# A change to a kernel

A Trainium2 kernel in raw Bass. Each change is traced through the code before it is run; then its result is given, and at the end why.

## The inputs

From the reference program:

~~~python
kernel_name = 'mk_adaln_d2_jaxref_r8_4b4669'
~~~

The reference program's inputs, by name, type and shape:

~~~text
L0_attn_x: float32 [16, 256, 128]
L0_attn_w_q: float32 [128, 1024]
L0_attn_w_kv: float32 [128, 1024]
L0_attn_w_o: float32 [1024, 128]
L0_attn_k_weights: float32 [1, 16, 1, 64]
L0_ffn_norm_weight: float32 [128]
L0_ffn_router_w: float32 [8, 128]
L0_ffn_router_b: float32 [8]
L0_ffn_fc1_w: float32 [8, 512, 128]
L0_ffn_fc1_b: float32 [8, 512]
L0_ffn_fc2_w: float32 [8, 128, 512]
L0_ffn_fc2_b: float32 [8, 128]
L0_c: float32 [16, 128]
L0_wmod: float32 [128, 768]
L1_attn_Wq: float32 [8, 16, 128, 64]
L1_attn_bq: float32 [8, 16, 64]
L1_attn_Wk: float32 [8, 16, 128, 64]
L1_attn_bk: float32 [8, 16, 64]
L1_attn_Wv: float32 [8, 16, 128, 64]
L1_attn_bv: float32 [8, 16, 64]
L1_attn_Wo: float32 [8, 1024, 128]
L1_attn_bo: float32 [8, 128]
L1_attn_ln1_s: float32 [8, 128]
L1_attn_ln1_b: float32 [8, 128]
L1_attn_W1: float32 [8, 128, 512]
L1_attn_b1: float32 [8, 512]
L1_attn_W2: float32 [8, 512, 128]
L1_attn_b2: float32 [8, 128]
L1_attn_ln2_s: float32 [8, 128]
L1_attn_ln2_b: float32 [8, 128]
L1_ffn_Wg: float32 [128, 8]
L1_ffn_We: float32 [8, 128, 128]
L1_ffn_be: float32 [8, 128]
L1_c: float32 [16, 128]
L1_wmod: float32 [128, 768]
~~~

## The kernel

This version passes the check below. Parts that the changes do not touch are left out, as marked.

~~~python
from contextlib import ExitStack
import numpy as np
import concourse.bass as bass
from concourse import mybir
F32 = mybir.dt.float32
F32R = mybir.dt.float32r
BF16 = mybir.dt.bfloat16
I32 = mybir.dt.int32
U32 = mybir.dt.uint32
ALU = mybir.AluOpType
ACT = mybir.ActivationFunctionType
AX = mybir.AxisListType
P = 128
BATCH, SEQ, D = 16, 256, 128
# ... lines 15 to 19 left out
LAYERS = 8
FF = 512
NF = FF // P
EXPERTS = 8
CAP = TOKENS // EXPERTS
MASKED = -1.0e6
MOD_EPS = 1e-5
SA, CA, GA, SB, CB, GB = range(6)
# ... lines 28 to 52 left out
        sb = lambda n, s, t=F32: ctx.enter_context(nc.sbuf_tensor(n, s, t))
# ... lines 54 to 133 left out
def causal_attention_phase(nc, sem, d, g):
    with ExitStack() as ctx:
        sb = lambda n, s, t=F32: ctx.enter_context(nc.sbuf_tensor(n, s, t))
        ps = lambda n, s: ctx.enter_context(nc.psum_tensor(n, s, F32))
# ... lines 138 to 183 left out
        def live(j, k):
            return not isinstance(j, int) or 0 <= 2 * PAIRS * j + k < UNITS
# ... lines 186 to 204 left out
        def _(act):
# ... lines 206 to 208 left out
            def drain_q(j, k):
                act.wait_ge(c["qkv_filled"], unit(j, k) + 2)
                if unit(0, k) >= PAIRS or not isinstance(j, int) or j:
# ... lines 212 to 217 left out
            def modulate(j, k):
                b = image(j, k)
                act.wait_ge(c["h_filled"], b + 2)
                act.activation(h[:].rearrange("p (i t) -> p i t", i=QT), spare, ACT.Identity,
                               bias=g["mod"][:, 0, SA, bass.ds(b, 1)], scale=g["mod"][:, 0, CA, bass.ds(b, 1)]).then_inc(c["h_ready"], 1)
# ... lines 223 to 225 left out
            def exponentials(j, k):
                s, at = k % 4, k % PAIRS
                act.wait_ge(c["negmax_ready"], unit(j, k) + 2)
                for head in range(2):
                    act.activation(probs[:, s, head, 0:P], pair[k % 2][:, head, 0:P], ACT.Exp, bias=negmax[:, at, head:head + 1],
                                   accum_out=sums[:, s, 0, head:head + 1])
                    last = act.activation(probs[:, s, head, P:384], pair[k % 2][:, head, P:384], ACT.Exp,
                                          bias=negmax[:, at, 2 + head:3 + head], accum_out=sums[:, s, 1, head:head + 1])
# ... lines 234 to 258 left out
        def _(dve):
            for k in range(2):
                dve.wait_ge(w_split_hi, k + 1)
                dve.tensor_tensor(w_lo[:, k, :], w_raw[:, k, :], w_hi[:, k, :].bitcast(F32), ALU.subtract).then_inc(w_split_lo, 1)
            def drain_kv(j, k):
                dve.wait_ge(c["q_drained"], unit(j, k) + 2)
                if unit(0, k) >= PAIRS or not isinstance(j, int) or j:
# ... lines 266 to 276 left out
            def normalise(j, k):
                b = image(j, k)
                dve.wait_ge(c["rstd_ready"], b + 2)
                for i in range(QT):
                    dve.tensor_scalar(xn[:, i, :], g["x"][:, bass.ds(b * QT + i, 1), :], moments[:, i, 0:1], rstd[:, i, :],
                                      ALU.subtract, ALU.mult).then_inc(c["xn_ready"], 1)
            def split_h(j, k):
# ... lines 284 to 287 left out
                dve.tensor_tensor(h_lo[:, s, :], h[:], h_hi[:, s, :].bitcast(F32), ALU.subtract).then_inc(c["h_split"], 1)
# ... lines 289 to 329 left out
        def _(pe):
# ... lines 331 to 336 left out
            def fill_qkv(j, k):
# ... lines 338 to 340 left out
                if chunk == 6 and (not isinstance(b, int) or b >= 1):
                    pe.wait_ge(c["o_ready"], b + 1)
                if not isinstance(u, int) or u >= 1:
# ... lines 344 to 346 left out
            def turn_kv(j, k):
                u, b, chunk = unit(j, k), image(j, k), k % PAIRS
                pe.wait_ge(c["kv_drained"], u + 2)
                if not isinstance(u, int) or u >= 1:
                    pe.wait_ge(c["kvtok_drained"], u + 1)
                if not isinstance(u, int) or u >= 5:
                    pe.wait_ge(c["y_t_ready"], u - 3)
                if chunk == 3 and (not isinstance(b, int) or b < BATCH - 1):
                    pe.wait_ge(c["h_ready"], b + 3)
                if chunk == 7 and (not isinstance(b, int) or b >= 1):
# ... lines 357 to 360 left out
            def turn_probs(j, k):
                u, s = unit(j, k), k % 4
                pe.wait_ge(c["norm_ready"], u + 2)
                for head in range(2):
                    if not isinstance(u, int) or u >= 1:
# ... lines 366 to 369 left out
            def values(j, k):
# ... lines 371 to 373 left out
                if not isinstance(u, int) or u >= 1:
                    pe.wait_ge(c["y_t_ready"], u + 1)
                pe.wait_ge(c["kvtok_drained"], u + (6 if live(j, k + 4) else 2))
                if at == 6 and (not isinstance(b, int) or b + 2 < BATCH):
                    pe.wait_ge(c["h_ready"], b + 4)
                if at == 2 and (not isinstance(b, int) or b >= 1):
# ... lines 380 to 389 left out
            def turn_x(j, k):
                b = image(j, k)
                pe.wait_ge(c["xn_ready"], QT * b + QT + 1)
                if not isinstance(b, int) or b >= 1:
# ... lines 394 to 415 left out
            def logits(j, k):
# ... lines 417 to 419 left out
                if not isinstance(u, int) or u >= 2:
# ... lines 421 to 451 left out
def router_phase(nc, sem, d, g):
    with ExitStack() as ctx:
        sb = lambda n, s, t=F32: ctx.enter_context(nc.sbuf_tensor(n, s, t))
        ps = lambda n, s: ctx.enter_context(nc.psum_tensor(n, s, F32))
# ... lines 456 to 474 left out
        w_in, b_in, w_ready, bn_done, stats_ready, var_ready, rstd_ready = (
            sem("r_" + n) for n in "w_in b_in w_ready bn_done stats_ready var_ready rstd_ready".split())
# ... lines 477 to 504 left out
        def _(act):
            def modulate(n, s):
                act.wait_ge(c["x_turned"], n + 2)
                for k in range(2):
                    cols = slice(k * SEQ, (k + 1) * SEQ)
                    act.activation(h_t[:, s, cols], turned_x[s][:, cols], ACT.Identity, bias=g["mod"][:, 0, SB, bass.ds(2 * n + k, 1)],
# ... lines 511 to 524 left out
        def _(dve):
            dve.wait_ge(w_in, 32)
            dve.tensor_scalar(router_w[:], router_w[:], g["norm_w"][:, 0:1], None, ALU.mult).then_inc(w_ready, 1)
            tile_moments(dve, g["x"], stats, moments, bn_done, stats_ready)
            def normalise(n, s):
                for i in range(GT):
                    dve.tensor_scalar(xn[:, s, i, :], g["x"][:, bass.ds(n * GT + i, 1), :], moments[:, bass.ds(n * GT + i, 1), 0:1],
                                      rstd[:, bass.ds(n * GT + i, 1)], ALU.subtract, ALU.mult).then_inc(c["xn_ready"], 1)
# ... lines 533 to 550 left out
        def _(pe):
# ... lines 552 to 569 left out
            pe.wait_ge(w_ready, 1)
            turn_x(0, 0)
            paired_turns(pe, TURNS, turn)
def choose_and_run_experts_phase(nc, sem, d, g):
    with ExitStack() as ctx:
        sb = lambda n, s, t=F32: ctx.enter_context(nc.sbuf_tensor(n, s, t))
        ps = lambda n, s: ctx.enter_context(nc.psum_tensor(n, s, F32))
# ... lines 577 to 584 left out
        BC = LAYERS * CH // P
# ... lines 586 to 590 left out
        before = sb("s_before", [P, P], BF16)
# ... lines 592 to 625 left out
        bias = sb("e_bias", [P, 2, BC])
# ... lines 627 to 630 left out
        w2 = sb("e_w2", [P, EXPERTS, NF, D])
        b1 = sb("e_b1", [P, EXPERTS, NF])
# ... lines 633 to 638 left out
        hid = sb("e_hid", [P, 2, NF, CAP])
# ... lines 640 to 654 left out
        names = ("zeroed cleared small_in w1_in w2_in w1_scaled w1_hi_ready w1_split x_turned xe_hi_ready xe_split h_filled h_ready "
# ... lines 656 to 660 left out
        def _(sp):
            flat = lambda b: b.rearrange("l (a c) -> (l a) c", c=BC)
            sp.dma_start(bias[:, 0, :], flat(d["bk"])).then_inc(bias_in, 16)
            sp.dma_start(bias[:, 1, :], flat(d["bq"])).then_inc(bias_in, 16)
            sp.dma_start(b1[:], d["fc1_b"]).then_inc(c["small_in"], 16)
            sp.dma_start(b2[:], d["fc2_b"].partition_broadcast(P)).then_inc(c["small_in"], 16)
            for e in range(0, EXPERTS, 2):
                sp.dma_start(w1_raw[:, e:e + 2, :], d["fc1_w"][:, e:e + 2, :]).then_inc(c["w1_in"], 16)
                sp.dma_start(w2[:, e:e + 2, :, :], d["fc2_w"][:, e:e + 2, :, :]).then_inc(c["w2_in"], 16)
# ... lines 670 to 728 left out
        def _(act):
# ... lines 730 to 732 left out
            for e in range(EXPERTS):
                s = e % 2
                act.wait_ge(c["w1_scaled"], e + 1)
                act.activation(w1_hi[:, s, :], w1[:, s, :], ACT.Copy).then_inc(c["w1_hi_ready"], 1)
# ... lines 737 to 740 left out
                for j in range(NF):
                    act.wait_ge(c["h_filled"], NF * e + j + 1)
                    act.activation(hid[:, s, j, :], h_ps[j % 2][:], ACT.Gelu, bias=b1[:, e, j:j + 1]).then_inc(c["h_ready"], 1)
        @block.vector
        def _(dve):
# ... lines 746 to 749 left out
            dve.tensor_tensor(shifted[:], prob[:], top[:].unsqueeze(1).broadcast_to(ET), ALU.subtract).then_inc(sub_done, 1)
# ... lines 751 to 797 left out
            dve.tensor_tensor(limit[:, 1:2], limit[:, 0:1], count_ps[:, 1:2], ALU.subtract).then_inc(step, 1)
# ... lines 799 to 807 left out
            dve.tensor_tensor(rest[0][:], prob[:], part[0][:], ALU.subtract).then_inc(parted, 1)
# ... lines 809 to 813 left out
            dve.tensor_tensor(rest[1][:], rest[0][:], part[1][:], ALU.subtract).then_inc(parted, 1)
# ... lines 815 to 825 left out
            dve.tensor_tensor(in_block[:], from_block[:, 0:QB, :], from_block[:, 1:QB + 1, :], ALU.subtract).then_inc(step, 1)
# ... lines 827 to 850 left out
            def split_biases():
                dve.wait_ge(bias_in, 32)
                dve.tensor_scalar(bias[:], bias[:], 1.0, None, ALU.add).then_inc(split_step, 1)
                dve.wait_ge(split_step, 1)
                dve.tensor_copy(bias_part[0][:], bias[:]).then_inc(split_step, 1)
                dve.wait_ge(split_step, 2)
                dve.tensor_tensor(bias_rest[0][:], bias[:], bias_part[0][:], ALU.subtract).then_inc(split_step, 1)
# ... lines 858 to 860 left out
                dve.tensor_tensor(bias_rest[1][:], bias_rest[0][:], bias_part[1][:], ALU.subtract).then_inc(split_step, 1)
                dve.wait_ge(split_step, 5)
                dve.tensor_copy(bias_part[2][:], bias_rest[1][:]).then_inc(split_step, 1)
            def split_weights(e):
                s = e % 2
                dve.wait_ge(c["w1_in"], 16 * (e // 2) + 16)
                if e >= 2:
                    dve.wait_ge(c["h_filled"], NF * (e - 1))
                dve.tensor_scalar(w1[:, s, :], w1_raw[:, e, :], g["norm_w"][:, 0:1], None, ALU.mult).then_inc(c["w1_scaled"], 1)
                dve.wait_ge(c["w1_hi_ready"], e + 1)
                dve.tensor_tensor(w1_lo[:, s, :], w1[:, s, :], w1_hi[:, s, :].bitcast(F32), ALU.subtract).then_inc(c["w1_split"], 1)
            def split_rows(e):
                s = e % 2
                dve.wait_ge(c["xe_hi_ready"], e + 1)
                dve.tensor_tensor(xe_lo[:, s, :], turned[:], xe_hi[:, s, :].bitcast(F32), ALU.subtract).then_inc(c["xe_split"], 1)
# ... lines 876 to 931 left out
        def _(pe):
# ... lines 933 to 970 left out
            def first_feed_forward(e):
# ... lines 972 to 974 left out
                for j in range(NF):
                    bank, cols = h_ps[j % 2], slice(j * P, (j + 1) * P)
                    if NF * e + j >= 2:
                        pe.wait_ge(c["h_ready"], NF * e + j - 1)
# ... lines 979 to 981 left out
            def second_feed_forward(e):
                s = e % 2
                pe.wait_ge(c["w2_in"], 16 * (e // 2) + 16)
                pe.wait_ge(c["h_ready"], NF * (e + 1))
                if e:
                    pe.wait_ge(c["ye_ready"], e)
                for b in range(QB):
                    for j in range(NF):
                        last = pe.matmul(y_ps[:, b, :], hid[:, s, j, b * P:(b + 1) * P], w2[:, e, j, :],
                                         start=(j == 0), stop=(j == NF - 1))
# ... lines 992 to 1017 left out
        sb = lambda n, s, t=F32: ctx.enter_context(nc.sbuf_tensor(n, s, t))
# ... lines 1019 to 1058 left out
def stack_entry_phase(nc, sem, d, g):
    with ExitStack() as ctx:
        sb = lambda n, s, t=F32: ctx.enter_context(nc.sbuf_tensor(n, s, t))
        ps = lambda n, s: ctx.enter_context(nc.psum_tensor(n, s, F32))
# ... lines 1063 to 1067 left out
        rstd = sb("n_rstd", [P, TILES])
        xn = sb("n_xn", [P, 2, GT, D])
        turned_x = [ps(f"n_turned_x{i}", [P, GT * P]) for i in range(2)]
        xn_ready, x_turned, state_t_ready = (sem("n_" + n) for n in "xn_ready x_turned state_t_ready".split())
        bn_done, stats_ready, var_ready, rstd_ready = (
            sem("n_" + n) for n in "bn_done stats_ready var_ready rstd_ready".split())
        block = ctx.enter_context(nc.Block())
        @block.gpsimd
        def _(pool):
            tile_rstd(pool, g, moments, var_eps, rstd, stats_ready, var_ready, rstd_ready)
        @block.scalar
        def _(act):
            for n in range(TURNS):
                act.wait_ge(x_turned, n + 1)
                for k in range(2):
                    cols = slice(k * SEQ, (k + 1) * SEQ)
                    last = act.activation(g["state_t"][:, n, cols], turned_x[n % 2][:, cols], ACT.Identity,
                                          bias=g["mod"][:, 1, SA, 2 * n + k:2 * n + k + 1],
                                          scale=g["mod"][:, 1, CA, 2 * n + k:2 * n + k + 1])
                last.then_inc(state_t_ready, 1)
            act.wait_ge(state_t_ready, TURNS)
        @block.vector
        def _(dve):
            tile_moments(dve, g["x"], stats, moments, bn_done, stats_ready)
            for n in range(TURNS):
                dve.wait_ge(rstd_ready, n + 1)
                if n >= 2:
                    dve.wait_ge(x_turned, n - 1)
                for i in range(GT):
                    t = n * GT + i
                    dve.tensor_scalar(xn[:, n % 2, i, :], g["x"][:, t, :], moments[:, t, 0:1], rstd[:, t:t + 1],
                                      ALU.subtract, ALU.mult).then_inc(xn_ready, 1)
        @block.tensor
        def _(pe):
            for n in range(TURNS):
                pe.wait_ge(xn_ready, GT * n + GT)
                if n >= 2:
                    pe.wait_ge(state_t_ready, n - 1)
                for i in range(GT):
                    last = pe.transpose(turned_x[n % 2][:, i * P:(i + 1) * P], xn[:, n % 2, i, :], g["ident"][:])
                last.then_inc(x_turned, 1)
def stack_phase(nc, sem, d, g):
    UNIT = 4 * P
    UNITS = LAYERS * (TOKENS // UNIT)
    PER = TOKENS // UNIT
    LN_EPS, Z_EPS, LEAST_SUM = 1e-6, 1e-6, 1e-30
    with ExitStack() as ctx:
        sb = lambda n, s, t=F32: ctx.enter_context(nc.sbuf_tensor(n, s, t))
        ps = lambda n, s: ctx.enter_context(nc.psum_tensor(n, s, F32))
        raw_w = sb("t_raw_w", [P, 3, CH])
        raw_o = sb("t_raw_o", [P, NC, D])
        raw_1 = sb("t_raw_1", [P, FF])
        raw_2 = sb("t_raw_2", [P, NF, D])
        raw_b = sb("t_raw_b", [P, 4, P], BF16)
        w_hi = sb("t_w_hi", [P, 3, CH], F32R)
        w_lo = sb("t_w_lo", [P, 3, CH], F32R)
# ... lines 1124 to 1130 stand in the diff
        params = sb("t_params", [P, LAYERS, 10])
        bv_all = sb("t_bv_all", [P, LAYERS, NC])
        x_hi = sb("t_x_hi", [P, 2, UNIT], F32R)
        x_lo = sb("t_x_lo", [P, 2, UNIT], F32R)
        exp_k = sb("t_exp_k", [P, 2 * UNIT])
        exp_q = sb("t_exp_q", [P, 2 * UNIT])
        feat_k = sb("t_feat_k", [P, 2, 2 * UNIT])
        feat_q = sb("t_feat_q", [P, 2, NC, UNIT])
        sum_k = sb("t_sum_k", [P, 2, 2, NC])
        sum_kv = sb("t_sum_kv", [P, 2, 2, NC])
        z_scale = sb("t_z_scale", [P, 2, 2, NC])
        kv_bias = sb("t_kv_bias", [P, 2, NC])
        kv_all = sb("t_kv_all", [P, 2, NC])
        least = sb("t_least", [P, 2, NC])
        inv_sum = sb("t_inv_sum", [P, 2, NC])
        neg_mean = sb("t_neg_mean", [P, 2, 2, NC])
        junk = sb("t_junk", [P, 2, SEQ])
        recip = sb("t_recip", [P, 2, 2 * UNIT])
        y1 = sb("t_y1", [P, UNIT])
# ... lines 1150 to 1156 stand in the diff
        stats = sb("t_stats", [P, 2, 4, 6])
        moments = sb("t_moments", [P, 2, 4, 2])
        var_eps = sb("t_var_eps", [P, 2, 4, 1])
        rstd = sb("t_rstd", [P, 2, 4, 1])
        k_ps = ps("t_k_ps", [P, 2 * UNIT])
        q_ps = ps("t_q_ps", [P, 2 * UNIT])
        v_ps = ps("t_v_ps", [P, UNIT])
        o_ps = ps("t_o_ps", [P, UNIT])
        m0 = ps("t_m0", [P, UNIT])
# ... lines 1166 to 1174 stand in the diff
        block = ctx.enter_context(nc.Block())
        layer_of = lambda u: u >> 3
        place_of = lambda u: u & 7
        KV_STEPS = 4
        def run(eng, step):
            for t in range(4):
                step(t, t)
            with eng.Fori(0, LAYERS - 1) as layer:
                for i in range(4, 12):
                    step(layer * PER + i, 4 + i, closing=layer + 1 if i == 7 else None, opening=layer + 1 if i == 8 else None)
            for t in range(UNITS - 4, UNITS + 4):
                step(t, t)
        def active(at, lag):
            return 0 <= at - lag < UNITS
        def layer_in_range(u):
            layer = layer_of(u)
            if not isinstance(layer, int):
                layer = nc.s_assert_within(layer, 0, LAYERS - 1, skip_runtime_bounds_check_because="units end at 63")
            return layer
        @block.sync
        def _(sp):
            start_counters(sp, c.values())
            sp.sem_inc(c["state_t_ready"], PER)
            sp.dma_start(params[:], d["params"]).then_inc(const_in, 16)
            sp.dma_start(bv_all[:], d["bv"]).then_inc(const_in, 16)
            sp.wait_ge(zeroed, 6)
            with sp.Fori(0, LAYERS) as n:
                once, thrice = sp.snap(n + 1), sp.snap(3 * n + 1)
                sp.wait_ge(c["w_ready"], thrice)
                sp.sem_inc(free_seen, 1)
                sp.dma_start(raw_w[:, 0, :], d["wk"][bass.ds(n, 1), :, :].rearrange("a p c -> (a p) c")).then_inc(c["raw_w_in"], 16)
                sp.dma_start(raw_w[:, 1, :], d["wq"][bass.ds(n, 1), :, :].rearrange("a p c -> (a p) c")).then_inc(c["raw_w_in"], 16)
                sp.dma_start(raw_w[:, 2, :], d["wv"][bass.ds(n, 1), :, :].rearrange("a p c -> (a p) c")).then_inc(c["raw_w_in"], 16)
                sp.wait_ge(c["b3_ready"], once)
                sp.sem_inc(free_seen, 1)
                for kind in range(2):
                    for half in range(2):
                        row = 32 * (2 * kind + half)
                        sp.dma_start(raw_b[row:row + 3, :, :],
                                     g["bias_dram"][:, kind, bass.ds(n, 1), :]
                                     .rearrange("p a (q h c) -> (p a) q h c", h=2, c=P)[:, :, half, :]).then_inc(c["raw_b_in"], 16)
                sp.wait_ge(c["wo_ready"], once)
                sp.sem_inc(free_seen, 1)
                sp.dma_start(raw_o[:], d["wo"][bass.ds(n, 1), :, :, :].rearrange("a p k c -> (a p) k c")).then_inc(c["raw_o_in"], 16)
                sp.wait_ge(c["w1_ready"], once)
                sp.sem_inc(free_seen, 1)
                sp.dma_start(raw_1[:], d["w1"][bass.ds(n, 1), :, :].rearrange("a p c -> (a p) c")).then_inc(c["raw_1_in"], 16)
                sp.wait_ge(c["w2_ready"], once)
                sp.sem_inc(free_seen, 1)
                sp.dma_start(raw_2[:], d["w2"][bass.ds(n, 1), :, :, :].rearrange("a p k c -> (a p) k c")).then_inc(c["raw_2_in"], 16)
        @block.tensor
        def _(pe):
            pe.wait_ge(zeroed, 6)
            ident = g["ident"][:]
            def biases(t, q):
                pe.wait_ge(c["k_ready"], 4 * t + q + 1)
                pe.wait_ge(c["q_ready"], 4 * t + q + 1)
                for kind, out in ((0, k_ps), (1, q_ps)):
                    for half in range(2):
                        rows = slice(32 * (2 * kind + half), 32 * (2 * kind + half) + 3)
                        pe.matmul(out[:, half * UNIT:(half + 1) * UNIT], b3[rows, q, :], ones_b[rows, :],
                                  start=True, stop=False, skip_group_check=True)
            def three_pass(out, kind, chunk, s, first):
                cols = slice(chunk * P, (chunk + 1) * P)
                pe.matmul(out, w_hi[:, kind, cols], x_hi[:, s, :], start=first, stop=False, skip_group_check=True)
                pe.matmul(out, w_hi[:, kind, cols], x_lo[:, s, :], start=False, stop=False, skip_group_check=True)
                return pe.matmul(out, w_lo[:, kind, cols], x_hi[:, s, :], start=False, stop=True, skip_group_check=True)
            def keys(t, s, q):
                for half in range(2):
                    last = three_pass(k_ps[:, half * UNIT:(half + 1) * UNIT], 0, 2 * q + half, s, False)
                last.then_inc(c["k_filled"], 1)
            def queries(t, s, q):
                for half in range(2):
                    last = three_pass(q_ps[:, half * UNIT:(half + 1) * UNIT], 1, 2 * q + half, s, False)
                last.then_inc(c["q_filled"], 1)
            def values(t, s, q, half):
                pe.wait_ge(c["v_drained"], 8 * t + 2 * q + half + 1)
                three_pass(v_ps[:], 2, 2 * q + half, s, True).then_inc(c["v_filled"], 1)
            def project(u, s, q):
                pe.wait_ge(c["att_ready"], 4 * u + q + 2)
                if q == 0:
                    pe.wait_ge(c["y1_ready"], u + 1)
                    pe.wait_ge(c["wo_ready"], layer_of(u) + 2)
                for chunk in (2 * q, 2 * q + 1):
                    last = pe.matmul(o_ps[:], wo[:, chunk, :], feat_q[:, s, chunk, :], start=(chunk == 0), stop=(chunk == NC - 1),
                                     skip_group_check=True)
                last.then_inc(c["o_filled"], 1)
            def first_feed_forward(u, j):
                bank, cols = (m1, m0)[j % 2], slice(j * P, (j + 1) * P)
                if j == 0:
                    pe.wait_ge(c["x1_split"], u + 2)
                    pe.wait_ge(c["w1_ready"], layer_of(u) + 2)
                else:
                    pe.wait_ge(c["hid_ready"], 4 * u + max(j, 1))
                pe.matmul(bank[:], w1_hi[:, cols], x1_hi[:], start=True, stop=False)
                pe.matmul(bank[:], w1_hi[:, cols], x1_lo[:], start=False, stop=False)
                pe.matmul(bank[:], w1_lo[:, cols], x1_hi[:], start=False, stop=True).then_inc(c["w1_filled"], 1)
            def second_feed_forward(u, follows):
                pe.wait_ge(c["hid_ready"], 4 * u + 5)
                pe.wait_ge(c["w2_ready"], layer_of(u) + 2)
# ... lines 1275 to 1281 stand in the diff
                    last = pe.transpose(bank[:, i * P:(i + 1) * P], y[:, i * P:(i + 1) * P], ident)
                last.then_inc(turned, 1)
            def step(t, at, closing=None, opening=None):
                s, r = at % 2, 1 - at % 2
                A, B, C, Dn, E = (active(at, k) for k in range(5))
                if C:
                    project(t - 2, s, 1)
                if Dn:
                    pe.wait_ge(c["n1_ready"], 4 * (t - 3) + 5)
                    turn(m1, y1, c["n1_turned"])
                if A:
                    pe.wait_ge(c["b3_ready"], layer_of(t) + 2)
                    biases(t, 0)
                    pe.wait_ge(c["x_split"], t + 2)
                    pe.wait_ge(c["w_ready"], 3 * layer_of(t) + 3)
                    queries(t, s, 0)
                    keys(t, s, 0)
                if B:
                    values(t - 1, r, 3, 0)
                if Dn:
                    first_feed_forward(t - 3, 0)
                if C:
                    project(t - 2, s, 2)
                    project(t - 2, s, 3)
                if B:
                    values(t - 1, r, 3, 1)
                if Dn:
                    if E:
                        pe.wait_ge(c["y2_ready"], t - 4 + 2)
                    first_feed_forward(t - 3, 1)
                if A:
                    biases(t, 1)
                    pe.wait_ge(c["w_ready"], 3 * layer_of(t) + 4)
                    values(t, s, 0, 0)
                    keys(t, s, 1)
                    queries(t, s, 1)
                if Dn:
                    first_feed_forward(t - 3, 2)
                if A:
                    values(t, s, 0, 1)
                if Dn:
                    first_feed_forward(t - 3, 3)
                if B:
                    project(t - 1, r, 0)
                if E:
                    pe.wait_ge(c["z2_ready"], t - 4 + 2)
                    if Dn:
                        pe.wait_ge(c["hid_ready"], 4 * (t - 3) + 5)
                    turn(m0, y2, c["z2_turned"])
                if A:
                    values(t, s, 1, 0)
                    biases(t, 2)
                    queries(t, s, 2)
                if C:
                    pe.wait_ge(c["z1_ready"], t - 2 + 2)
                    if Dn:
                        pe.wait_ge(c["hid_ready"], 4 * (t - 3) + 4)
                    turn(m1, y1, c["z1_turned"])
                if A:
                    keys(t, s, 2)
                if E:
                    pe.wait_ge(c["n2_ready"], 4 * (t - 4) + 5)
                    turn(m0, y2, c["n2_turned"])
                if A:
                    values(t, s, 1, 1)
                if Dn:
                    second_feed_forward(t - 3, E)
                if A:
                    values(t, s, 2, 0)
                    biases(t, 3)
                    keys(t, s, 3)
                    queries(t, s, 3)
                    values(t, s, 2, 1)
            run(pe, step)
        @block.scalar
        def _(act):
            act.wait_ge(const_in, 32)
            def param(u, k):
                return params[:, bass.ds(layer_in_range(u), 1), k]
            def split_x(t, s):
                act.wait_ge(c["state_t_ready"], t + 2)
                if not isinstance(t, int) or t >= 2:
                    act.wait_ge(c["v_filled"], 8 * (t - 2) + 9)
# ... lines 1365 to 1371 stand in the diff
            def exp_keys(t, q):
                act.wait_ge(c["k_filled"], 4 * t + q + 2)
                act.activation(exp_k[:], k_ps[:], ACT.Exp, bias=-1.0).then_inc(c["k_exp"], 1)
            def exp_queries(t, q):
                act.wait_ge(c["q_filled"], 4 * t + q + 2)
                act.activation(exp_q[:], q_ps[:], ACT.Exp, bias=-1.0).then_inc(c["q_exp"], 1)
            def log_z(u, s, q):
                if q == 0:
                    act.wait_ge(c["scale_ready"], u + 2)
                act.wait_ge(c["att_ready"], 4 * u + q)
                for k in range(2):
                    for n in range(2):
                        chunk, cols = 2 * q + k, slice(n * SEQ, (n + 1) * SEQ)
                        last = act.activation(recip[:, q % 2, k * UNIT + n * SEQ:k * UNIT + (n + 1) * SEQ],
                                              feat_q[:, s, chunk, cols], ACT.Ln, bias=1.0,
                                              scale=z_scale[:, s, n, chunk:chunk + 1])
                last.then_inc(c["ln_ready"], 1)
            def exp_z(u, q):
                act.wait_ge(c["ln_ready"], 4 * u + q + 2)
                act.activation(recip[:, q % 2, :], recip[:, q % 2, :], ACT.Exp, scale=-1.0).then_inc(c["recip_ready"], 1)
            def step(t, at, closing=None, opening=None):
                s, r = at % 2, 1 - at % 2
                A, B, C, Dn, E = (active(at, k) for k in range(5))
                if at == 0:
                    act.preload_act_table_set("natural_log_exp_and_others")
                    for k in range(3):
                        swap(0, k)
                    split_x(0, 0)
                if Dn:
                    act.wait_ge(c["n1_turned"], t - 3 + 2)
                    act.activation(x1[:, r, :], m1[:], ACT.Identity, bias=param(t - 3, 7), scale=param(t - 3, 6)).then_inc(c["x1_ready"], 1)
                if C:
                    exp_z(t - 2, 2)
                if A:
                    exp_queries(t, 0)
                if C:
                    exp_z(t - 2, 3)
                if B:
                    log_z(t - 1, r, 0)
                if A:
                    exp_keys(t, 0)
                if E:
                    act.wait_ge(c["w2_filled"], t - 4 + 2)
                    act.activation(y2[:], m0[:], ACT.Gelu_apprx_tanh, bias=param(t - 4, 5)).then_inc(c["y2_ready"], 1)
                if Dn:
                    first_gelu(t - 3, 0)
                if C:
                    act.wait_ge(c["o_filled"], 4 * (t - 2) + 5)
                    act.activation(y1[:], o_ps[:], ACT.Gelu_apprx_tanh, bias=param(t - 2, 0)).then_inc(c["y1_ready"], 1)
                if opening is not None:
                    act.wait_ge(c["v_filled"], 8 * (t - 1) + 9)
                    swap(opening, 2)
                if Dn:
                    first_gelu(t - 3, 1)
                if A or B:
                    act.preload_act_table_set("natural_log_exp_and_others")
                if B:
# ... lines 1429 to 1432 left out
                if Dn:
# ... lines 1434 to 1442 left out
                if E:
                    act.wait_ge(c["n2_turned"], t - 4 + 2)
                    act.activation(g["state_t"][:, bass.ds(place_of(t - 4), 1), :], m0[:].unsqueeze(1), ACT.Identity,
                                   bias=param(t - 4, 9), scale=param(t - 4, 8)).then_inc(c["state_t_ready"], 1)
# ... lines 1447 to 1463 left out
        def _(dve):
            dve.wait_ge(const_in, 32)
            dve.wait_ge(zeroed, 6)
            def swap_bias(layer):
                dve.wait_ge(c["raw_b_in"], 64 * layer + 65)
                dve.tensor_copy(b3[:], raw_b[:]).then_inc(c["b3_ready"], 1)
            def swap(layer, k):
                dve.wait_ge(c["w_hi_ready"], 3 * layer + k + 2)
                dve.tensor_tensor(w_lo[:, k, :], raw_w[:, k, :], w_hi[:, k, :].bitcast(F32), ALU.subtract).then_inc(c["w_ready"], 1)
            def feature_k(t, s, q):
                dve.wait_ge(c["k_exp"], 4 * t + q + 2)
                if not isinstance(t, int) or 4 * t + q >= 1:
                    dve.wait_ge(c["v_drained"], 8 * t + 2 * q - 1)
                for k in range(2):
                    for n in range(2):
                        cols = slice(k * UNIT + n * SEQ, k * UNIT + (n + 1) * SEQ)
# ... lines 1480 to 1482 left out
            def values(t, s, q, k):
# ... lines 1484 to 1486 left out
                for n in range(2):
                    last = dve.tensor_tensor_reduce(junk[:, n, :], v_ps[:, n * SEQ:(n + 1) * SEQ],
                                                    feat_k[:, q % 2, k * UNIT + n * SEQ:k * UNIT + (n + 1) * SEQ], 1.0, 0.0,
# ... lines 1490 to 1510 left out
            def attention(u, s, q):
# ... lines 1512 to 1514 left out
                for k in range(2):
                    for n in range(2):
                        chunk, cols = 2 * q + k, slice(n * SEQ, (n + 1) * SEQ)
                        last = dve.tensor_scalar(feat_q[:, s, chunk, cols], recip[:, q % 2, k * UNIT + n * SEQ:k * UNIT + (n + 1) * SEQ],
# ... lines 1519 to 1528 left out
            def normalise(u, j, bank, out, rstd_ready, ready):
                dve.wait_ge(rstd_ready, u + 2)
                for i in range(4):
                    dve.tensor_scalar(out[:, i * P:(i + 1) * P], bank[:, i * P:(i + 1) * P], moments[:, j, i, 0:1], rstd[:, j, i, :],
                                      ALU.subtract, ALU.mult).then_inc(ready, 1)
            def step(t, at, closing=None, opening=None):
                s, r = at % 2, 1 - at % 2
                A, B, C, Dn, E = (active(at, k) for k in range(5))
# ... lines 1537 to 1544 left out
                if Dn:
                    normalise(t - 3, 0, m1, y1, c["rstd1_ready"], c["n1_ready"])
# ... lines 1547 to 1556 left out
                if Dn:
                    dve.wait_ge(c["x1_ready"], t - 3 + 2)
                    dve.tensor_copy(x1_hi[:], x1[:, r, :]).then_inc(c["x1_hi_ready"], 1)
# ... lines 1560 to 1568 left out
                if B:
                    values(t - 1, r, 3, 1)
                if E:
                    dve.wait_ge(c["y2_ready"], t - 4 + 2)
                    dve.tensor_tensor(y2[:], y2[:], x1[:, s, :], ALU.add).then_inc(c["z2_ready"], 1)
                if B:
                    finish_sums(t - 1, r)
                if opening is not None:
                    swap(opening, 2)
                if A:
                    values(t, s, 0, 0)
                if B:
                    attention(t - 1, r, 0)
                if A:
                    feature_k(t, s, 1)
                    values(t, s, 0, 1)
                    feature_q(t, s, 1)
                if E:
                    layernorm_stats(t - 4, 1, m0, c["z2_turned"], c["bn2_done"], c["stats2_ready"])
                if C:
                    dve.wait_ge(c["y1_ready"], t - 2 + 2)
                    dve.tensor_tensor(y1[:].unsqueeze(1), y1[:].unsqueeze(1), g["state_t"][:, bass.ds(place_of(t - 2), 1), :],
                                      ALU.add).then_inc(c["z1_ready"], 1)
                if A:
                    values(t, s, 1, 0)
                if E:
                    normalise(t - 4, 1, m0, y2, c["rstd2_ready"], c["n2_ready"])
                if C:
                    layernorm_stats(t - 2, 0, m1, c["z1_turned"], c["bn1_done"], c["stats1_ready"])
                if A:
                    feature_q(t, s, 2)
                    values(t, s, 1, 1)
                    feature_k(t, s, 2)
            run(dve, step)
        @block.gpsimd
        def _(pool):
            pool.memset(ones_b[:], 1.0).then_inc(zeroed, 1)
            pool.memset(b3[:], 0.0).then_inc(zeroed, 1)
            pool.memset(raw_b[:], 0.0).then_inc(zeroed, 1)
            pool.memset(ln_eps[:], LN_EPS).then_inc(zeroed, 1)
            pool.memset(carrier[:], 0.0).then_inc(zeroed, 1)
            pool.memset(pool_carrier[:], 0.0).then_inc(zeroed, 1)
            pool.wait_ge(zeroed, 6)
            def carry(k):
                pool.tensor_tensor(pool_carrier[:, k:k + 1], ln_eps[:, 0:1], ln_eps[:, 0:1], ALU.add)
            def copy(out, in_):
                return pool.tensor_scalar(out, in_, 1.0, 0.0, ALU.mult, ALU.add)
            def swap_wo(layer):
                pool.wait_ge(c["raw_o_in"], 16 * layer + 17)
                carry(0)
                copy(wo[:], raw_o[:]).then_inc(c["wo_ready"], 1)
            def swap_w1(layer):
                pool.wait_ge(c["raw_1_in"], 16 * layer + 17)
                carry(1)
                copy(w1_hi[:], raw_1[:]).then_inc(c["w1_hi_ready"], 1)
                pool.wait_ge(c["w1_hi_ready"], layer + 2)
                pool.tensor_tensor(w1_lo[:], raw_1[:], w1_hi[:].bitcast(F32), ALU.subtract).then_inc(c["w1_ready"], 1)
# ... lines 1626 to 1637 stand in the diff
                                   x_hi[:, s, :].bitcast(F32).unsqueeze(1), ALU.subtract).then_inc(c["x_split"], 1)
            def step(t, at, closing=None):
                s, r = at % 2, 1 - at % 2
                C, Dn, E = (active(at, k) for k in (2, 3, 4))
                if at == 0:
                    split_x(0, 0)
# ... lines 1644 to 1652 stand in the diff
                    rstd_of(t - 2, 0, c["stats1_ready"], c["var1_ready"], c["rstd1_ready"])
                if active(at, 0) and at != UNITS - 1:
                    split_x(t + 1, r)
            swap_wo(0)
            swap_w1(0)
            swap_w2(0)
            for t in range(4):
                step(t, t)
            with pool.Fori(0, LAYERS - 1) as layer:
                t0 = layer * PER
                for i in range(4, 12):
                    t = t0 + i
                    step(t, 4 + i, closing=layer + 1 if i == 9 else None)
                    if i == 10:
                        pool.wait_ge(c["w1_filled"], 4 * (t - 3) + 5)
                        swap_w1(layer + 1)
                        pool.wait_ge(c["w2_filled"], t - 3 + 2)
                        swap_w2(layer + 1)
            for t in range(UNITS - 4, UNITS + 4):
                step(t, t)
def stack_exit_phase(nc, sem, d, g):
    with ExitStack() as ctx:
        GT = 4
        TURNS = TILES // GT
        gated = ctx.enter_context(nc.sbuf_tensor("x_gated", [P, 2, GT * P], F32))
        turned = [ctx.enter_context(nc.psum_tensor(f"x_turned{i}", [P, GT, D], F32)) for i in range(2)]
        gated_ready, turned_back, x_added = (sem("x_" + n) for n in "gated_ready turned_back x_added".split())
        block = ctx.enter_context(nc.Block())
        @block.scalar
        def _(act):
            for n in range(TURNS):
                if n >= 2:
                    act.wait_ge(turned_back, n - 1)
                for k in range(2):
                    last = act.activation(gated[:, n % 2, k * SEQ:(k + 1) * SEQ], g["state_t"][:, n, k * SEQ:(k + 1) * SEQ],
                                          ACT.Copy, scale=g["mod"][:, 1, GA, 2 * n + k:2 * n + k + 1])
                last.then_inc(gated_ready, 1)
        @block.vector
        def _(dve):
            for n in range(TURNS):
                dve.wait_ge(turned_back, n + 1)
                x = g["x"][:, n * GT:(n + 1) * GT, :]
                dve.tensor_tensor(x, x, turned[n % 2][:], ALU.add).then_inc(x_added, 1)
            dve.wait_ge(x_added, TURNS)
        @block.tensor
        def _(pe):
            for n in range(TURNS):
                pe.wait_ge(gated_ready, n + 1)
                if n >= 2:
                    pe.wait_ge(x_added, n - 1)
                for i in range(GT):
                    last = pe.transpose(turned[n % 2][:, i, :], gated[:, n % 2, i * P:(i + 1) * P], g["ident"][:])
                last.then_inc(turned_back, 1)
def top2_phase(nc, sem, d, g):
    with ExitStack() as ctx:
        sb = lambda n, s, t=F32: ctx.enter_context(nc.sbuf_tensor(n, s, t))
        ps = lambda n, s: ctx.enter_context(nc.psum_tensor(n, s, F32))
# ... lines 1710 to 1743 left out
        bias = sb("m_bias", [P, 2, GT, D])
# ... lines 1745 to 1750 left out
        w_in, b_in, b_zeroed, w_hi_ready, w_split, made, diag_ready, gate_filled, gate_copied, bn_done, stats_ready, var_ready, rstd_ready = (
            sem("m_" + n) for n in "w_in b_in b_zeroed w_hi_ready w_split made diag_ready gate_filled gate_copied bn_done stats_ready "
# ... lines 1753 to 1769 left out
        def _(pool):
# ... lines 1771 to 1775 left out
            with pool.Fori(0, TURNS // 2) as m:
                for s in range(2):
                    n = 2 * m + s
                    x = g["x"][:, bass.ds(n * GT, GT), :]
                    for k in range(2):
# ... lines 1781 to 1785 left out
                        pool.tensor_tensor(part, part, bias[:, s, 2 * k:2 * k + 2, :], ALU.add).then_inc(c["added"], 1)
# ... lines 1787 to 1793 left out
        def _(act):
            act.wait_ge(w_in, 32)
            act.activation(w_hi[:], w_raw[:], ACT.Copy).then_inc(w_hi_ready, 1)
# ... lines 1797 to 1801 left out
            def modulate(n, s):
                act.wait_ge(c["h_filled"], n + 2)
                for k in range(2):
                    cols = slice(k * SEQ, (k + 1) * SEQ)
                    act.activation(h[:, cols], h_ps[:, cols], ACT.Identity, bias=g["mod"][:, 1, SB, bass.ds(2 * n + k, 1)],
# ... lines 1807 to 1809 left out
            def turn(n, s, more):
# ... lines 1811 to 1818 left out
                act.activation(bias[:, s, :, :], bias_ps[:], ACT.Copy).then_inc(c["bias_ready"], 1)
# ... lines 1820 to 1822 left out
        def _(dve):
            tile_moments(dve, g["x"], stats, moments, bn_done, stats_ready)
            dve.wait_ge(w_hi_ready, 1)
            dve.tensor_tensor(w_lo[:], w_raw[:], w_hi[:].bitcast(F32), ALU.subtract).then_inc(w_split, 1)
            def normalise(n):
                for i in range(GT):
                    dve.tensor_scalar(xn[:, i, :], g["x"][:, bass.ds(n * GT + i, 1), :], moments[:, bass.ds(n * GT + i, 1), 0:1],
                                      rstd[:, bass.ds(n * GT + i, 1)], ALU.subtract, ALU.mult).then_inc(c["xn_ready"], 1)
            def split_h(n, s):
                dve.wait_ge(c["h_hi_ready"], n + 2)
                dve.tensor_tensor(h_lo[:, s, :], h[:], h_hi[:, s, :].bitcast(F32), ALU.subtract).then_inc(c["h_split"], 1)
            def gates(n):
# ... lines 1835 to 1840 left out
                dve.tensor_tensor(rest[:], logits_ps[:], over(top), ALU.subtract).then_inc(c["shifted"], 1)
# ... lines 1842 to 1972 left out
        sb = lambda n, s, t=F32: ctx.enter_context(nc.sbuf_tensor(n, s, t))
# ... lines 1974 to 2012 left out
def laid_out(a):
# ... lines 2014 to 2016 left out
    return {
# ... lines 2018 to 2022 left out
        "fc1_b": a["L0_ffn_fc1_b"].reshape(EXPERTS, NF, P).transpose(2, 0, 1),
        "fc2_w": a["L0_ffn_fc2_w"].reshape(EXPERTS, D, NF, P).transpose(3, 0, 2, 1),
# ... lines 2025 to 2030 left out
        "w1": a["L1_attn_W1"], "w2": a["L1_attn_W2"].reshape(LAYERS, NF, P, D).transpose(0, 2, 1, 3),
        "params": np.concatenate([a["L1_attn_bo"][:, None], a["L1_attn_b1"].reshape(LAYERS, NF, P), a["L1_attn_b2"][:, None],
# ... lines 2033 to 2049 left out
~~~

## The check

Each version is built for the chip and then run in the instruction-level simulator with its race detector on. The run must end, and the outputs must be finite and agree with the reference within bounds. A version can fail by a data race, a semaphore race, a deadlock, NaN or inf, wrong values, a read of memory that it has not written, or a refusal by the build. The simulator fills memory that was never written with NaN and refuses most reads of bytes that still belong to an earlier tile. The race detector takes semaphore waits and drains, with what follows from them, as order. Queue order serves between TensorE's matmuls and transposes, except in the row-tile case below; on another engine it does not order a compute instruction's write after an earlier compute instruction's read, whatever the distance. It also counts as data races, when nothing orders them, two engines on one PSUM bank and 32-partition quadrant, reads included; two matmuls from different row tiles of one tiling mode into one bank and quadrant; and two Pool instructions in which different Q7 cores both read or both write the same 16 partitions, the cores being counted from each operand's start partition. A wait on an engine's compute instruction covers its earlier compute instructions. Most reads of SBUF or PSUM bytes last written under another tensor's name are refused, padding included.

## Change 1, to the kernel above

~~~diff
--- before.py
+++ after.py
@@ -1124,7 +1124,8 @@
         wo = sb("t_wo", [P, NC, D])
         w1_hi = sb("t_w1_hi", [P, FF], F32R)
         w1_lo = sb("t_w1_lo", [P, FF], F32R)
-        w2 = sb("t_w2", [P, NF, D])
+        w2_hi = sb("t_w2_hi", [P, NF, D], F32R)
+        w2_lo = sb("t_w2_lo", [P, NF, D], F32R)
         b3 = sb("t_b3", [P, 4, P], BF16)
         ones_b = sb("t_ones_b", [P, UNIT], BF16)
         ln_eps = sb("t_ln_eps", [P, 4])
@@ -1150,7 +1151,9 @@
         x1 = sb("t_x1", [P, 2, UNIT])
         x1_hi = sb("t_x1_hi", [P, UNIT], F32R)
         x1_lo = sb("t_x1_lo", [P, UNIT], F32R)
-        hid = sb("t_hid", [P, NF, UNIT])
+        hid = sb("t_hid", [P, 2, UNIT])
+        hid_hi = sb("t_hid_hi", [P, NF, UNIT], F32R)
+        hid_lo = sb("t_hid_lo", [P, NF, UNIT], F32R)
         y2 = sb("t_y2", [P, UNIT])
         carrier = sb("t_carrier", [P, 4])
         pool_carrier = sb("t_pool_carrier", [P, 5])
@@ -1166,9 +1169,9 @@
         m1 = ps("t_m1", [P, UNIT])
         names = ("k_filled k_exp k_ready q_filled q_exp q_less_one q_ready v_filled v_drained kv_step scale_ready kv_ready "
                  "ln_ready recip_ready att_ready o_filled y1_ready z1_ready z1_turned bn1_done stats1_ready var1_ready rstd1_ready "
-                 "n1_ready n1_turned x1_ready x1_hi_ready x1_split w1_filled hid_ready w2_filled y2_ready z2_ready z2_turned "
+                 "n1_ready n1_turned x1_ready x1_hi_ready x1_split w1_filled hid_ready hid_hi_ready hid_split w2_filled y2_ready z2_ready z2_turned "
                  "bn2_done stats2_ready var2_ready rstd2_ready n2_ready n2_turned state_t_ready x_hi_ready x_split "
-                 "w_hi_ready w_ready b3_ready wo_ready w1_hi_ready w1_ready w2_ready "
+                 "w_hi_ready w_ready b3_ready wo_ready w1_hi_ready w1_ready w2_hi_ready w2_ready "
                  "raw_w_in raw_b_in raw_o_in raw_1_in raw_2_in").split()
         c = {n: sem("t_" + n) for n in names}
         zeroed, const_in, free_seen = sem("t_zeroed"), sem("t_const_in"), sem("t_free_seen")
@@ -1275,7 +1278,10 @@
                 if follows:
                     pe.wait_ge(c["state_t_ready"], u - 1 + 2 + PER)
                 for j in range(NF):
-                    last = pe.matmul(m0[:], w2[:, j, :], hid[:, j, :], start=(j == 0), stop=(j == NF - 1))
+                    pe.wait_ge(c["hid_split"], 4 * u + j + 2)
+                    pe.matmul(m0[:], w2_hi[:, j, :], hid_hi[:, j, :], start=(j == 0), stop=False)
+                    pe.matmul(m0[:], w2_hi[:, j, :], hid_lo[:, j, :], start=False, stop=False)
+                    last = pe.matmul(m0[:], w2_lo[:, j, :], hid_hi[:, j, :], start=False, stop=(j == NF - 1))
                 last.then_inc(c["w2_filled"], 1)
             def turn(bank, y, turned):
                 for i in range(4):
@@ -1365,7 +1371,8 @@
                 act.activation(x_hi[:, s, :].unsqueeze(1), g["state_t"][:, bass.ds(place_of(t), 1), :], ACT.Copy).then_inc(c["x_hi_ready"], 1)
             def first_gelu(u, j):
                 act.wait_ge(c["w1_filled"], 4 * u + j + 2)
-                act.activation(hid[:, j, :], (m1, m0)[j % 2][:], ACT.Gelu_apprx_tanh, bias=param(u, 1 + j)).then_inc(c["hid_ready"], 1)
+                act.wait_ge(c["hid_split"], 4 * u + max(j, 1))
+                act.activation(hid[:, j % 2, :], (m1, m0)[j % 2][:], ACT.Gelu_apprx_tanh, bias=param(u, 1 + j)).then_inc(c["hid_ready"], 1)
             def swap(layer, k):
                 act.wait_ge(c["raw_w_in"], 48 * layer + 49)
                 act.activation(w_hi[:, k, :], raw_w[:, k, :], ACT.Copy).then_inc(c["w_hi_ready"], 1)
@@ -1626,12 +1633,22 @@
             def swap_w2(layer):
                 pool.wait_ge(c["raw_2_in"], 16 * layer + 17)
                 carry(2)
-                copy(w2[:], raw_2[:]).then_inc(c["w2_ready"], 1)
+                copy(w2_hi[:], raw_2[:]).then_inc(c["w2_hi_ready"], 1)
+                pool.wait_ge(c["w2_hi_ready"], layer + 2)
+                pool.tensor_tensor(w2_lo[:], raw_2[:], w2_hi[:].bitcast(F32), ALU.subtract).then_inc(c["w2_ready"], 1)
             def rstd_of(u, j, stats_ready, var_ready, rstd_ready):
                 pool.wait_ge(stats_ready, 4 * u + 5)
                 pool.tensor_tensor(var_eps[:, j, :, :], moments[:, j, :, 1:2], ln_eps[:].unsqueeze(2), ALU.add).then_inc(var_ready, 1)
                 pool.wait_ge(var_ready, u + 2)
                 pool.tensor_tensor(rstd[:, j, :, :], var_eps[:, j, :, :], g["neghalf"][:, 0:4].unsqueeze(2), ALU.pow).then_inc(rstd_ready, 1)
+            def split_hid(u, j):
+                pool.wait_ge(c["hid_ready"], 4 * u + j + 2)
+                if j == 0 and (not isinstance(u, int) or u >= 1):
+                    pool.wait_ge(c["w2_filled"], u + 1)
+                carry(3 + j % 2)
+                copy(hid_hi[:, j, :], hid[:, j % 2, :]).then_inc(c["hid_hi_ready"], 1)
+                pool.wait_ge(c["hid_hi_ready"], 4 * u + j + 2)
+                pool.tensor_tensor(hid_lo[:, j, :], hid[:, j % 2, :], hid_hi[:, j, :].bitcast(F32), ALU.subtract).then_inc(c["hid_split"], 1)
             def split_x(t, s):
                 pool.wait_ge(c["x_hi_ready"], t + 2)
                 pool.tensor_tensor(x_lo[:, s, :].unsqueeze(1), g["state_t"][:, bass.ds(place_of(t), 1), :],
@@ -1644,9 +1661,14 @@
                 if Dn:
                     pool.wait_ge(c["x1_hi_ready"], t - 3 + 2)
                     pool.tensor_tensor(x1_lo[:], x1[:, r, :], x1_hi[:].bitcast(F32), ALU.subtract).then_inc(c["x1_split"], 1)
+                    split_hid(t - 3, 0)
                 if closing is not None:
                     pool.wait_ge(c["o_filled"], 4 * (t - 2) + 5)
                     swap_wo(closing)
+                if Dn:
+                    split_hid(t - 3, 1)
+                    split_hid(t - 3, 2)
+                    split_hid(t - 3, 3)
                 if E:
                     rstd_of(t - 4, 1, c["stats2_ready"], c["var2_ready"], c["rstd2_ready"])
                 if C:
~~~

### Trace

1. The diff, hunk by hunk.
 - `w2` (F32) becomes `w2_hi` and `w2_lo`, both `[P, NF, D]` F32R.
 - `hid` shrinks to `[P, 2, UNIT]`; `hid_hi` and `hid_lo`, `[P, NF, UNIT]` F32R, are new.
 - Semaphores `hid_hi_ready`, `hid_split` and `w2_hi_ready` are new.
 - PE `second_feed_forward`: a wait on `hid_split` and three matmuls per `j`, into `m0`.
 - ACT `first_gelu`: a wait on `hid_split`; the output goes to slot `j % 2`.
 - Pool `swap_w2`: a hi copy, a wait and a lo subtract.
 - Pool `split_hid`: new; uses `pool_carrier` columns 3 and 4.
 - Pool `step`: `split_hid` 0 before `swap_wo`, 1 to 3 after it, `rstd_of` behind them.

2. Space. Per partition, `w2` goes from 2 KiB to 4 and hidden storage from 8 to 4 + 8 + 8 = 20, so growth is 14 KiB. Eight chunks give CH = 1024. The large stack tensors are raw 21, `w_hi`/`w_lo` 24, `wo` 4, `w1` pair 4, `w2` pair 4, `b3` and `ones_b` 2, `x` pair 8, `exp` pair 8, `feat_k` 8, `feat_q` 32, `junk` 2, `recip` 8, `y1` 2, `x1` 4, `x1` pair 4, hidden 20, `y2` 2: 157 KiB, plus small ones. The globals `x` and `state_t` have 16 KiB each by their indices. About 190 KiB stands against roughly 208 usable; smaller globals are left out, so the exact total cannot be formed. PSUM is untouched. Three semaphores are added; the total count is in left-out lines, and this phase's list goes from 55 to 58.

3. Operand legality. `copy(hid_hi[:, j, :], hid[:, j % 2, :])` and the subtract read and write SBUF only, so Pool is allowed. Both matmul operands are F32R in every one of the three passes. Output is 512 fp32, one bank. `pool_carrier` has 5 columns, and `carry(3 + j % 2)` names 3 or 4: inside.

4. Counter base. `start_counters(sp, c.values())` covers new names; its body is left out, but waits such as `raw_o_in, 16 * layer + 17` show a base of 1. `hid_split` after (u, j) is 4u + j + 2. PE waits exactly that. For u = 0, j = 3 it is 5; for u = 63, j = 3 it is 257, reached by 256 increments. `hid_hi_ready` has the same count. `w2_hi_ready` at layer L is L + 2, matching.

5. Does ACT overwrite a `hid` slot still being read? The wait is `4 * u + max(j, 1)`.
 - u = 0, j = 0 and 1: value 1, the base; nothing was there before.
 - u = 0, j = 2: value 2, which is split (0,0), the previous user of slot 0. j = 3: value 3, split (0,1).
 - u = 5, j = 0: 21, which is split (4,3), later than the needed (4,2) at 20. j = 1: 21, exactly (4,3).
 - u = 63, j = 3: 255, split (63,1).
 The increment sits on the subtract, behind the copy, so both reads are covered. The race does not exist.

6. Is `hid_hi`/`hid_lo` overwritten under PE? For j = 0 and u >= 1, Pool waits `w2_filled >= u + 1`, the finish of unit u-1, whose increment is on the last matmul. Slots j = 1 to 3 follow in Pool's program behind that wait. Pool's own earlier read of `hid_hi` by the subtract is another matter, because queue order does not order a write after an earlier read there. That subtract raises `hid_split`, PE waits for it before the matmuls, and `w2_filled` comes back: ordered. The read of `hid_hi` after its copy has its own wait on `hid_hi_ready`. The Trainium skill states that consecutive Pool instructions are no barrier between cores; here the start partition is the same and the wait is there as well.

7. Carriers: `carry(3)` at j = 0 and again at j = 2 write one column. Between them Pool waits for `hid_hi_ready` of j = 0, which covers the earlier carry. The same holds for column 4 and from unit to unit. `swap_w2` keeps column 2, unchanged.

8. Weights. `swap_w2(layer + 1)` runs after `w2_filled, t - 3 + 2` with i = 10, the last unit of the layer, so PE has read both parts. Pool's earlier subtract read of `w2_hi` is ordered through `w2_ready`, PE and `w2_filled`. SP refills `raw_2` after `w2_ready`, now on the subtract, behind both raw reads. The first `swap_w2(0)` writes both parts before any matmul can pass `w2_ready >= 2`.

9. Can the new waits close a cycle? Take a middle step t with u = t-3. Pool raises `x1_split`, then waits for gelu 0. Gelu 0 needs PE's first feed-forward 0, which needs `x1_split`, already given, and `w2_filled` of u-1 was issued in PE's step t-1. Pool's part of step t-1 (rstd, `split_x`) precedes its step t, so that turn's LayerNorm is served. Closing: Pool waits for `o_filled` at 4(t-2) + 5, project q = 3, which PE issues before its feed-forward 1 and which needs `exp_z` and attention, ahead of gelus 2 and 3. `raw_o` for that layer depends on swaps of the previous layer only.

10. Gelu 2 waits for split 0, before `swap_wo`; gelu 3 waits for split 1, just after it. PE's feed-forward 2 and 3 need gelu 0 and 1 only. The remaining doubt: does anything ahead of gelu 3 need the postponed `rstd_of`? `rstd2` needs `z2_turned`, and PE's turn of `m0` already waits `hid_ready, 4 * (t - 3) + 5`, which is gelu 3. `rstd1` of t-2 serves the next step's `n1_ready`. `split_x(t + 1)` serves the next step too. PE's `second_feed_forward` waits for split 3, which waits only for gelu 3. ACT's exact place of gelus 2 and 3 is in left-out lines, yet those PE waits force them ahead of the `n2_turned` read. No cycle is found.

11. Ends. At t = 3, u = 0 skips the `w2_filled` wait. At t = 66, u = 63 splits normally. At t = 67 `Dn` is false and only `rstd_of` runs. At i = 10 the after-step waits are on PE work that needs only what Pool has already done in that step.

12. `m0`: the group opens with `start=(j == 0)` on the first pass and every later pass adds; the waits between passes do not let another matmul into the bank, since PE's program is in order. Gelu 3's read of `m0` precedes through `hid_ready 4u + 5`, and the state write's read through `state_t_ready`. Values: hi·hi + hi·lo + lo·hi, dropping only lo·lo, as the other split products do.

13. Weighing: no fault was met. The riskiest new access is ACT's gelu into the two-slot `hid` while Pool still splits it, closed by `act.wait_ge(c["hid_split"], 4 * u + max(j, 1))`; the overwrite of `hid_hi` is closed by the `w2_filled` wait. Residual risk lies in unseen totals of space and semaphores and in the left-out ACT order. The forecast is that the version passes.

Verdict before the run: it passes the check (chance of passing: 86 in 100).

### Result

The version passed the check.

## Why change 1 passed

A near version failed with a data race:

~~~text
PsumBankConflict: PSUM bank conflict (core 0): PE WRITE(t_m0) and the earlier Activation READ(t_m0) both use PSUM bank 6, partitions 0-31, and nothing orders them: the earlier instruction is Activation instruction #1275 and engine PE is only synchronized with Activation instructions through #1274.
Prior Instruction I-9177 : ACT Activation wait:S[t_hid_split]>=3 out=[dt.float32@t_hid_set+512:[[1024, 128], [1, 512]]] in=[dt.float32@t_m0_set:[[512, 128], [1, 512]], dt.float32@t_params_set+4:[[80, 128], [10, 1]], 1, 0] func=ActivationFunctionType.Gelu_apprx_tanh  update:S[t_hid_ready]++1
[cut]
~~~

From that version to this one:

~~~diff
--- before.py
+++ after.py
@@ -1274,4 +1274,5 @@
                 pe.matmul(bank[:], w1_lo[:, cols], x1_hi[:], start=False, stop=True).then_inc(c["w1_filled"], 1)
             def second_feed_forward(u, follows):
+                pe.wait_ge(c["hid_ready"], 4 * u + 5)
                 pe.wait_ge(c["w2_ready"], layer_of(u) + 2)
                 if follows:
~~~

The easiest place to break was the first write into `m0` in `second_feed_forward`. Gelu 3 reads `(m1, m0)[j % 2]`, which is `m0` for j = 3, and the first matmul then writes that bank. The new wait before it, `pe.wait_ge(c["hid_split"], 4 * u + j + 2)`, asks at j = 0 only for split 0. That says nothing of gelu 3. The order comes from the kept line `pe.wait_ge(c["hid_ready"], 4 * u + 5)`: with a base of 1, gelu 3 raises the counter to 4u + 5.

The near version lacks exactly that line, and its message names PE's write and an Activation read of `t_m0`. The Activation instruction waits for `t_hid_split` >= 3 and writes at offset 512, slot 1. This fits u = 0, j = 3, because 4 * 0 + max(3, 1) = 3. At t = 3, E is false, so the turn of `m0`, whose `4 * (t - 3) + 5` wait covers gelu 3 in steps with both E and Dn, is skipped. For u = 0 the removed line was the only order.

The rule, that two engines on one bank and quadrant need an order, is in the message and in the Trainium skill's PSUM page. The page reports a hardware error for accesses that meet; the near version on a chip is not run.

The trace in hindsight. Step 12 decided it for the place the near version shows: "Gelu 3's read of `m0` precedes through `hid_ready 4u + 5`". It did not say that at u = 0 this wait stands alone, and step 13 ranked the two-slot `hid` above it; step 5 closes that slot correctly.

The recount agrees: 58 names, 14 KiB of growth, 157 KiB of listed tensors, and 4u + 5 = 257 at u = 63.

The pass settles, for the simulator, the doubts on unseen space and semaphore totals (step 2) and on a wait cycle. Steps 9 and 10 rested partly on left-out ACT and vector lines, and step 4 on the left-out body of `start_counters`.

To carry over. When a change gives a consumer finer per-slice waits, check whether an older, coarser wait in the same function also orders a PSUM bank's last reader before its next write. Test the first trip, where other branches that carry the same wait may be skipped.
